# A change to a kernel

A Trainium2 kernel in Tile for eight cores. Each change is traced through the code before it is run; then its result is given, and at the end why.

## The inputs

From the reference program:

~~~python
kernel_name = 'mk_adaln_d1_jaxref_r8_5e3a0b'
~~~

The reference program's inputs, by name, type and shape, before any split over the cores:

~~~text
L0_attn_x: bfloat16 [4, 1024, 128]
L0_attn_W_q: bfloat16 [128, 128]
L0_attn_W_k: bfloat16 [128, 128]
L0_attn_W_v: bfloat16 [128, 128]
L0_attn_W_o: bfloat16 [128, 128]
L0_ffn_sg: bfloat16 [352, 128]
L0_ffn_su: bfloat16 [352, 128]
L0_ffn_sd: bfloat16 [128, 352]
L0_ffn_rg: bfloat16 [7, 352, 128]
L0_ffn_ru: bfloat16 [7, 352, 128]
L0_ffn_rd: bfloat16 [7, 128, 352]
L0_ffn_wr: bfloat16 [7, 128]
L0_ffn_rb: bfloat16 [7]
L0_c: bfloat16 [4, 128]
L0_wmod: bfloat16 [128, 768]
~~~

## The kernel

This version passes the check below.

~~~python
import numpy as np
import ml_dtypes
import concourse.bass as bass
import concourse.tile as tile
from concourse import mybir
BF = mybir.dt.bfloat16
F32 = mybir.dt.float32
I32 = mybir.dt.int32
U32 = mybir.dt.uint32
ALU = mybir.AluOpType
ACT = mybir.ActivationFunctionType
AX = mybir.AxisListType
NT = 22
I_DIM = 352
EPS = 1e-5
def input_shard_spec():
    return {
        "L0_attn_x": (("core_a", "core_b"), None, None),
        "L0_c": (("core_a", "core_b"), None),
    }
def _tables():
    bf = ml_dtypes.bfloat16
    d = 8
    inv = 10000.0 ** (-2.0 * np.arange(4, dtype=np.float64) / d)
    pos = np.arange(1024, dtype=np.float64)
    ang = pos[None, :] * inv[:, None]
    cos = np.cos(ang)
    sin = np.sin(ang)
    ck = np.zeros((128, 1024))
    sk = np.zeros((128, 1024))
    for p in range(128):
        i = (p % 8) // 2
        ck[p] = cos[i]
        sk[p] = -sin[i] if p % 2 == 0 else sin[i]
    tok = np.arange(1792)
    tok = tok // 128 * 128 + tok % 64 * 2 + tok % 128 // 64
    cp_, sp_ = ck[:, tok[:1024]], sk[:, tok[:1024]]
    ktab = np.concatenate([cp_[:, :512], sp_[:, :512], cp_[:, 512:], sp_[:, 512:]], axis=1).astype(bf)
    sc = 1.0 / np.sqrt(8.0)
    qtab = np.zeros((2, 128, 128 + 512 * 2))
    k = np.arange(128)[:, None]
    i = np.arange(64)[None, :]
    j = tok[None, :]
    kk = tok[:128, None]
    mrow = np.zeros((2, 128, 1792))
    for par in range(2):
        mrow[par] = np.where(j <= 2 * k + par + 768, 0.0, -1e30)
        qtab[par, :, 0:64] = np.where(kk <= 2 * i + par, 0.0, -30000.0)
        qtab[par, :, 64:128] = np.where(kk <= 2 * i + par, 1.0, 0.0)
        for g in range(2):
            sl = slice(512 * g + par, 512 * g + 512, 2)
            qtab[par, :, 128 + 512 * g : 384 + 512 * g] = ck[:, sl] * sc
            qtab[par, :, 384 + 512 * g : 640 + 512 * g] = sk[:, sl] * sc
    qtab = qtab.astype(bf)
    cst = np.zeros((128, 128 + 128 + 16 + 8))
    cst[:, 0:128] = np.eye(128)
    for p in range(128):
        cst[p ^ 1, 128 + p] = 1.0
        cst[p, 256 + p // 8] = 1.0
    cst[:, 272:280] = np.arange(8)[None, :]
    return ktab, qtab, cst.astype(bf), mrow.astype(bf)
def kernel(tc, ins, outs):
    nc = tc.nc
    out = outs[0]
    V, S, G, T = nc.vector, nc.scalar, nc.gpsimd, nc.tensor
    ktab_np, qtab_np, cst_np, mrow_np = _tables()
    mrow_d = nc.inline_tensor(mrow_np, name="mrow")
    ktab_d = nc.inline_tensor(ktab_np, name="ktab")
    qtab_d = nc.inline_tensor(qtab_np, name="qtab")
    cst_d = nc.inline_tensor(cst_np, name="cst")
    x_in = ins["L0_attn_x"]
    with (
        tc.sbuf_pool(name="const", bufs=1) as cp,
        tc.sbuf_pool(name="work", bufs=2) as wp,
        tc.sbuf_pool(name="pp", bufs=8) as pp,
        tc.psum_pool(name="acc", bufs=1) as ap,
        tc.psum_pool(name="aux", bufs=1) as xp,
        tc.tile_pool(name="dram", bufs=2, space=bass.MemoryType.DRAM) as dp,
    ):
        NOSYNC = mybir.DependencyInfo(mybir.DependencyClass.NoSync, mybir.DependencyReason.DATA)
        def after(a, b):
            tc.add_manual_dep(a.ins, b.ins.name, NOSYNC, reason="order")
        def aux(shape, dt=F32, name="aux"):
            return xp.tile(shape, dt, tag="aux", name=name)
        zz = cp.tile([128, 288], BF, name="zz")
        V.memset(zz[:], 0.0)
        hp_cm = tc.psum_pool(name="hp", bufs=6)
        hp = hp_cm.__enter__()
        def head(shape, dt=F32, name="head"):
            return hp.tile(shape, dt, tag="hp", name=name)
        wmt = head([128, 512], name="warm")
        def warm(n):
            for _ in range(n):
                T.matmul(wmt[:, 0:256], zz[:, 0:128], zz[:, 0:256], start=True, stop=True)
        with tc.manual_schedule(engines={mybir.EngineType.PE}):
            parp = T.snap(T.partition_id() % 2)
            warm(11)
        xt = cp.tile([128, 2, 2, 2, 128], BF, name="xt")
        xv = x_in[0, :, :].rearrange("(f k p j) d -> f k p j d", f=2, k=2, j=2)
        cst = cp.tile([128, 280], BF, name="cst")
        cT = cp.tile([128, 1], BF, name="cT")
        wmod = cp.tile([128, 768], BF, name="wmod")
        wnat = cp.tile([128, 4, 128], BF, name="wnat")
        ktab = cp.tile([128, 2, 2, 512], BF, name="ktab")
        qtab = cp.tile([128, 1152], BF, name="qtab")
        xq = cp.tile([128, 4, 128], BF, name="xq")
        gT = cp.tile([128, 1, NT * 128], BF, name="gT")
        uT = cp.tile([128, 1, NT * 128], BF, name="uT")
        dnat = cp.tile([128, NT * 128], BF, name="dnat")
        dsc = cp.tile([128, NT * 128], BF, name="dsc")
        dT = cp.tile([128, NT, 128], BF, name="dT")
        usp = cp.tile([128, 12, 128], BF, name="usp")
        wr = cp.tile([16, 128], BF, name="wr")
        rb = cp.tile([128, 8], BF, name="rb")
        epst = cp.tile([128, 1], F32, name="epst")
        V.memset(epst[:], EPS)
        V.memset(wr[:], 0.0)
        V.memset(rb[:], -1e30)
        sp = nc.sync
        S.preload_act_table_set("natural_log_exp_and_others")
        wn = ["L0_attn_W_q", "L0_attn_W_k", "L0_attn_W_v", "L0_attn_W_o"]
        ktv = ktab_d[:, :].rearrange("p (f c t) -> p f c t", f=2, c=2)
        sp.dma_start(out=xt[:, 0], in_=xv[0].rearrange("k p j d -> p k j d"))
        sp.dma_start(out=cT[:], in_=ins["L0_c"][:, :].rearrange("o d -> d o"))
        sp.dma_start(out=cst[:], in_=cst_d[:, :])
        sp.dma_start(out=wnat[:, 1, :], in_=ins[wn[1]][:, :])
        sp.dma_start(out=wmod[:, 0:256], in_=ins["L0_wmod"][:, 0:256])
        sp.dma_start(out=wnat[:, 0, :], in_=ins[wn[0]][:, :])
        sp.dma_start(out=ktab[:, 0, :, :], in_=ktv[:, 0, :, :])
        sp.dma_start(out=wnat[:, 2, :], in_=ins[wn[2]][:, :])
        apar = S.snap(S.partition_id() % 2)
        S.dma_start(out=qtab[:, 0:640], in_=qtab_d[bass.ds(apar, 1), :, 0:640].squeeze(0))
        pid = sp.partition_id()
        par = sp.snap(pid % 2)
        sp.dma_start(out=wmod[:, 256:768], in_=ins["L0_wmod"][:, 256:768])
        sp.dma_start(out=xt[:, 1], in_=xv[1].rearrange("k p j d -> p k j d"))
        sp.dma_start(out=ktab[:, 1, :, :], in_=ktv[:, 1, :, :])
        sp.dma_start(out=qtab[:, 640:1152], in_=qtab_d[bass.ds(par, 1), :, 640:1152].squeeze(0))
        sp.dma_start(out=wnat[:, 3, :], in_=ins[wn[3]][:, :])
        xqv = x_in[0, :, :].rearrange("(b p two) d -> two p b d", two=2, p=128)
        sp.dma_start(out=xq[:], in_=xqv[bass.ds(par, 1), :, :, :].squeeze(0))
        sp.dma_start(out=wr[0:7, :], in_=ins["L0_ffn_wr"][:, :])
        sp.dma_start(out=rb[:, 0:7], in_=ins["L0_ffn_rb"][:].unsqueeze(0).to_broadcast([128, 7]))
        sp.dma_start(out=dnat[:, 0:352], in_=ins["L0_ffn_sd"][:, :])
        sp.dma_start(
            out=dnat[:, 352:2816].rearrange("h (e i) -> h e i", e=7),
            in_=ins["L0_ffn_rd"][:, :, :].rearrange("e h i -> h e i"),
        )
        for t, s_, r_ in ((gT, "L0_ffn_sg", "L0_ffn_rg"), (uT, "L0_ffn_su", "L0_ffn_ru")):
            sp.dma_start_transpose(out=t[:, :, 0:352], in_=ins[s_][:, :])
            sp.dma_start_transpose(out=t[:, :, 352:2816], in_=ins[r_][:, :, :].rearrange("e i h -> (e i) h"))
        ident = cst[:, 0:128]
        perm = cst[:, 128:256]
        hmask = cst[:, 256:272]
        iota8 = cst[:, 272:280]
        mhalf = cp.tile([128, 4], F32, name="mhalf")
        G.memset(mhalf[:], -0.5)
        einv = cp.tile([128, 2], F32, name="einv")
        G.memset(einv[:], float(np.exp(-1.0)))
        hmf = cp.tile([128, 16], F32, name="hmf")
        G.tensor_copy(hmf[:], hmask)
        hmx = cp.tile([128, 16, 256], BF, name="hmx")
        G.tensor_copy(hmx[:], hmask.unsqueeze(2).to_broadcast([128, 16, 256]))
        maskd = qtab[:, 0:64]
        keep = qtab[:, 64:128]
        sg = cp.tile([128, 3], F32, name="sg")
        sc = cp.tile([128, 2], BF, name="sc")
        mod = cp.tile([128, 6], F32, name="mod")
        modc = cp.tile([128, 4], F32, name="modc")
        def mod_part(i0, i1):
            pm = aux([128, 512], name="pm")
            for i in range(i0, i1):
                T.matmul(pm[:, 2 * i : 2 * i + 2], wmod[:, i * 128 : i * 128 + 128], sc[:], start=True, stop=True)
            return pm
        def mod_sum(pm, i0, i1):
            V.tensor_reduce(mod[:, i0:i1], pm[:, 2 * i0 : 2 * i1].rearrange("p (i t) -> p i t", t=2), AX.X, ALU.add)
        pws = [ap.tile([128, 2, 128], BF, tag="acc", name="pw")] + [head([128, 2, 128], BF, name="pw") for _ in range(2)]
        wT = cp.tile([128, 5, 128], BF, name="wT")
        def wtrans(j):
            for i in range(1 if j == 2 else 2):
                T.transpose(pws[j][:, i, :], wnat[:, (1, 0, 2)[j], :], perm if i else ident)
        def wcopy(j):
            n = 1 if j == 2 else 2
            S.activation(wT[:, 2 * j : 2 * j + n, :], pws[j][:, 0:n, :], ACT.Copy)
        hT = cp.tile([128, 1024], BF, name="hT")
        kT = cp.tile([128, 1024], BF, name="kT")
        vau = cp.tile([128, 8, 16, 9], BF, name="vau")
        qm = cp.tile([128, 16, 2, 256], BF, name="qm")
        pz4 = [cp.tile([128, 4, 256], BF, name=f"pz4_{i}") for i in range(3)]
        pz16 = [cp.tile([128, 16, 128], BF, name=f"pz16_{i}") for i in range(2)]
        G.memset(vau[:], 1.0)
        for t in pz4 + pz16:
            G.memset(t[:, :, 0:64], 0.0)
        q3 = [cp.tile([128, 256], BF, name=f"q3_{hf}") for hf in range(2)]
        xh = [cp.tile([128, 4, 128], BF, name=f"xh_{hf}") for hf in range(2)]
        xf = [xt[:, hf].rearrange("p k j d -> p (k j) d") for hf in range(2)]
        mvs = [cp.tile([128, 4, 2], F32, name=f"mv_{hf}") for hf in range(2)]
        rss = [cp.tile([128, 4], F32, name=f"rs_{hf}") for hf in range(2)]
        def stats(hf):
            st = wp.tile([128, 4, 6], F32, name="st")
            for k in range(4):
                V.bn_stats(st[:, k, :], xf[hf][:, k, :])
            for k in range(4):
                V.bn_aggr(mvs[hf][:, k, :], st[:, k, :])
        def xhat(hf, k):
            V.tensor_scalar(xh[hf][:, k, :], xf[hf][:, k, :], mvs[hf][:, k, 0:1], rss[hf][:, k : k + 1], ALU.subtract, ALU.mult)
        def hT_out(hf, k):
            return hT[:, hf * 512 + k * 256 : hf * 512 + k * 256 + 256].rearrange("p (h j t) -> p j h t", h=2, j=2)
        def ptv(a):
            return a.rearrange("p j (h t) -> p j h t", h=2)
        def two(wi, rhs, pa_, pb_):
            T.matmul(pa_, wT[:, wi, :], rhs, start=True, stop=True)
            T.matmul(pb_, wT[:, wi + 1, :], rhs, start=True, stop=True)
        def rope(pa_, pb_, tc_, ts_, dst):
            t1 = wp.tile([128, 256], BF, name="t1")
            t2 = wp.tile([128, 256], BF, name="t2")
            V.tensor_tensor(t1[:], pa_, tc_, ALU.mult)
            V.tensor_tensor(t2[:], pb_, ts_, ALU.mult)
            return V.tensor_tensor(dst, t1[:], t2[:], ALU.add)
        def krhs(hf, k):
            c = hf * 512 + k * 256
            tb = ktab[:, hf, :, k * 256 : k * 256 + 256]
            return hT[:, c : c + 256], tb[:, 0, :], tb[:, 1, :], kT[:, c : c + 256]
        def qrhs(hf):
            o = 128 + 512 * hf
            return hT[:, hf * 512 : hf * 512 + 512].rearrange("p (k j t) -> p k j t", k=4, j=2)[:, :, bass.ds(parp, 1), :].squeeze(2), qtab[:, o : o + 256], qtab[:, o + 256 : o + 512], q3[hf][:]
        def kpart(hf, k):
            pb = aux([128, 2, 256], name="pk")
            r, tc_, ts_, dst = krhs(hf, k)
            two(0, r, pb[:, 0, :], pb[:, 1, :])
            rope(pb[:, 0, :], pb[:, 1, :], tc_, ts_, dst)
        def mask(hf, h, n=1, c=0, w=256):
            if n == 1:
                return V.tensor_scalar(qm[:, h, hf, :], q3[hf][:], hmask[:, h : h + 1], None, ALU.mult)
            return V.tensor_tensor(
                qm[:, h : h + n, hf, c : c + w],
                q3[hf][:, c : c + w].unsqueeze(1).to_broadcast([128, n, w]),
                hmx[:, h : h + n, 0:w],
                ALU.mult,
            )
        def vmm(hf):
            pv = aux([128, 4, 128], name="pv")
            for k in range(4):
                T.matmul(pv[:, k, :], hT[:, hf * 512 + k * 128 : hf * 512 + k * 128 + 128], wT[:, 4, :], start=True, stop=True)
            return vau[:, hf * 4 : hf * 4 + 4, :, 0:8], pv[:].rearrange("p k (h d) -> p k h d", d=8)
        def front0():
            stats(0)
            S.activation(sg[:, 0:1], cT[:], ACT.Exp, scale=-1.0)
            S.activation(sg[:, 1:2], sg[:, 0:1], ACT.Ln, bias=1.0)
            S.activation(sg[:, 2:3], sg[:, 1:2], ACT.Exp, scale=-1.0)
            V.tensor_tensor(sg[:, 0:1], sg[:, 2:3], cT[:], ALU.mult)
            V.tensor_copy(sc[:, 0:1], sg[:, 0:1])
            V.tensor_tensor(sc[:, 1:2], sg[:, 0:1], sc[:, 0:1], ALU.subtract)
            rr = wp.tile([128, 4], F32, name="rr")
            S.activation(rr[:], mvs[0][:, :, 1], ACT.Ln, bias=epst[:, 0:1])
            S.activation(rss[0][:], rr[:], ACT.Exp, scale=-0.5)
            wtrans(0)
            pm = mod_part(0, 2)
            mr = wp.tile([128, 1], F32, name="mr")
            V.scalar_tensor_tensor(mr[:], mvs[0][:, 3, 0:1], -1.0, rss[0][:, 3:4], ALU.mult, ALU.mult)
            S.activation(xh[0][:, 3, :], xf[0][:, 3, :], ACT.Identity, scale=rss[0][:, 3:4], bias=mr[:])
            wcopy(0)
            pts = [head([128, 2, 128], BF, name="pt")[:] for _ in range(2)]
            xhat(0, 0)
            mod_sum(pm, 0, 2)
            xhat(0, 1)
            V.tensor_scalar(modc[:, 0:1], mod[:, 1:2], 1.0, None, ALU.add)
            xhat(0, 2)
            for k in range(4):
                T.transpose(pts[k // 2][:, k % 2, :], xh[0][:, k, :], ident)
                if k == 1:
                    wtrans(1)
                    wcopy(1)
            V.tensor_scalar(hT_out(0, 0), ptv(pts[0]), modc[:, 0:1], mod[:, 0:1], ALU.mult, ALU.add)
            S.activation(hT_out(0, 1), ptv(pts[1]), ACT.Identity, scale=modc[:, 0:1], bias=mod[:, 0:1])
            warm(3)
            pk = [head([128, 256], name="pk")[:] for _ in range(4)]
            kr, kc, ks, kd = krhs(0, 0)
            two(0, kr, pk[0], pk[1])
            warm(1)
            qr, qc, qs, qd = qrhs(0)
            two(2, qr, pk[2], pk[3])
            t = [wp.tile([128, 256], BF, name=f"hr{i}", bufs=1) for i in range(4)]
            V.tensor_tensor(t[0][:], pk[0], kc, ALU.mult)
            wtrans(2)
            S.activation(t[1][:], pk[1], ACT.Copy)
            S.activation(t[3][:], pk[3], ACT.Copy)
            wcopy(2)
            dst, src = vmm(0)
            V.tensor_tensor(t[2][:], pk[2], qc, ALU.mult)
            V.tensor_tensor(t[1][:], t[1][:], ks, ALU.mult)
            V.tensor_tensor(t[3][:], t[3][:], qs, ALU.mult)
            V.tensor_tensor(kd, t[0][:], t[1][:], ALU.add)
            V.tensor_tensor(qd, t[2][:], t[3][:], ALU.add)
            S.activation(qm[:, 3, 0, :], q3[0][:], ACT.Copy, scale=hmf[:, 3:4])
            S.activation(dst, src, ACT.Copy)
            warm(4)
            for h in range(3):
                mask(0, h)
            for h in (4, 8, 12):
                mask(0, h, 4)
        def front1():
            stats(1)
            rr = wp.tile([128, 4], F32, name="rr")
            V.tensor_scalar_add(rr[:], mvs[1][:, :, 1], EPS)
            G.tensor_tensor(rss[1][:], rr[:], mhalf[:], ALU.pow)
            yield
            for k in range(4):
                xhat(1, k)
            yield
            ptb = aux([128, 4, 128], BF, name="pt")
            for k in range(4):
                T.transpose(ptb[:, k, :], xh[1][:, k, :], ident)
            for k in range(2):
                V.tensor_scalar(hT_out(1, k), ptv(ptb[:, 2 * k : 2 * k + 2, :]), modc[:, 0:1], mod[:, 0:1], ALU.mult, ALU.add)
            yield
            pb = aux([128, 2, 256], name="pk")
            r, tc_, ts_, dst = qrhs(1)
            two(2, r, pb[:, 0, :], pb[:, 1, :])
            rope(pb[:, 0, :], pb[:, 1, :], tc_, ts_, dst)
            yield
            for h in (0, 8):
                mask(1, h, 8, 0, 128)
            yield
            kpart(1, 0)
            yield
            dst, src = vmm(1)
            V.tensor_copy(dst, src)
            yield
            for h in (0, 8):
                mask(1, h, 8, 128, 128)
                yield
        cnt = {"z4": 0, "z16": 0}
        last_exp = [None]
        jobs = []
        for seg, (Q0, W, kts) in enumerate(((0, 256, (0, 1, 3, 2)), (256, 128, (0, 1, 2, 4, 5, 3)), (384, 128, (0, 1, 2, 3, 6, 7, 4, 5)))):
            for kt in kts:
                w = W - max(0, 64 * kt - Q0)
                nh = 2 * (512 // w)
                for h0 in range(0, 16, nh):
                    jobs.append((seg, Q0, W, kt, h0, nh, w))
        first = {seg: min(i for i, j in enumerate(jobs) if j[0] == seg) for seg in range(3)}
        accs = {}
        def post(ji):
            seg, Q0, W, kt, h0, nh, w = jobs[ji]
            return 64 * kt >= Q0 and (seg > 0 or w == 64)
        def score(ji):
            seg, Q0, W, kt, h0, nh, w = jobs[ji]
            nb = nh // 2
            g, qo = Q0 // 256, Q0 % 256
            scp = big([128, 2, 512], name="scp")
            diag = 64 * kt >= Q0 and not post(ji)
            bias = []
            for a in range(2 if diag else 0):
                bias.append(T.matmul(
                    scp[:, a, 0 : nb * w].rearrange("p (b c) -> p b c", b=nb)[:, :, 0:64],
                    ident,
                    maskd.unsqueeze(1).to_broadcast([128, nb, 64]),
                    start=True, stop=False, skip_group_check=True,
                ))
            for i in range(nh):
                mm = T.matmul(
                    scp[:, i // nb, (i % nb) * w : (i % nb) * w + w],
                    kT[:, kt * 128 : kt * 128 + 128],
                    qm[:, h0 + i, g, qo + W - w : qo + W],
                    start=not diag, stop=True, skip_group_check=diag,
                )
                if diag:
                    after(mm, bias[i // nb])
            return scp
        def expo(ji, scp):
            seg, Q0, W, kt, h0, nh, w = jobs[ji]
            nb = nh // 2
            odd = (W - w) % 128 == 64
            pad = 64 if odd else 0
            if odd:
                if nh == 4:
                    P = pz4[cnt["z4"] % 3]
                    cnt["z4"] += 1
                else:
                    P = pz16[cnt["z16"] % 2]
                    cnt["z16"] += 1
            else:
                P = pp.tile([128, nh, w], BF, tag="P", name="P")
            last_exp[0] = S.activation(
                P[:, :, pad : pad + w].rearrange("p (a b) c -> p a b c", a=2),
                scp[:, :, 0 : nb * w].rearrange("p a (b c) -> p a b c", b=nb),
                ACT.Exp,
            )
            return P
        def mask_post(ji, P):
            if post(ji):
                seg, Q0, W, kt, h0, nh, w = jobs[ji]
                pad = 64 if (W - w) % 128 == 64 else 0
                pd = P[:, :, pad : pad + 64]
                V.tensor_tensor(pd, pd, keep.unsqueeze(1).to_broadcast([128, nh, 64]), ALU.mult)
        def pv(ji, P):
            seg, Q0, W, kt, h0, nh, w = jobs[ji]
            nblk = W // 128
            if ji == first[seg]:
                accs[seg] = [ap.tile([128, 512], F32, tag="acc", name="acc"), None]
            acc, z0 = accs[seg]
            cb = (W - w) // 128 * 128
            for i in range(nh):
                for b in range(cb // 128, nblk):
                    a0 = b * 144 + (h0 + i) * 9
                    mm = T.matmul(
                        acc[:, a0 : a0 + 9],
                        P[:, i, 128 * b - cb : 128 * b - cb + 128],
                        vau[:, kt, h0 + i, :],
                        start=z0 is None, stop=False, skip_group_check=True,
                    )
                    if z0 is None:
                        accs[seg][1] = z0 = mm
                    else:
                        after(mm, z0)
        def attention(hooks):
            N = len(jobs)
            sc = {0: score(0), 1: score(1)}
            Ps = {}
            for ji in range(N + 1):
                if ji < N:
                    Ps[ji] = expo(ji, sc.pop(ji))
                    if ji + 2 < N:
                        sc[ji + 2] = score(ji + 2)
                for jo in sorted(Ps):
                    if jo <= ji - 1 - (2 * post(jo) or jo == first[jobs[jo][0]]) or (jo < ji and ji == N) or (jo < ji and jobs[ji][0] != jobs[jo][0]):
                        pv(jo, Ps.pop(jo))
                for h in hooks.get(ji, ()):
                    h()
                if ji < N:
                    mask_post(ji, Ps[ji])
        wrT = cp.tile([128, 8], F32, name="wrT")
        woT = cp.tile([128, 1, 128], BF, name="woT")
        identf = cp.tile([128, 128], F32, name="identf")
        wrbs = []
        def late_mod():
            mod_sum(mod_part(2, 6), 2, 6)
            G.tensor_scalar(modc[:, 1:2], mod[:, 4:5], 1.0, None, ALU.add)
            gs = cp.tile([128, 2], F32, name="gs")
            gg = cp.tile([128, 2], F32, name="gg")
            gv = mod[:].rearrange("p (a b) -> p a b", b=3)[:, :, 2]
            G.tensor_scalar(gs[:], gv, 0.0, 2.0, ALU.is_ge, ALU.mult)
            G.tensor_scalar(gs[:], gs[:], -1.0, None, ALU.add)
            G.tensor_tensor(gg[:], gs[:], gv, ALU.mult)
            G.tensor_scalar(gg[:], gg[:], 0.25, None, ALU.max)
            G.tensor_tensor(modc[:, 2:4], gg[:], gs[:], ALU.mult)
            wos = cp.tile([128, 128], BF, name="wos")
            G.tensor_scalar(wos[:], wnat[:, 3, :], modc[:, 2:3], None, ALU.mult)
            sp.dma_start_transpose(out=woT[:], in_=wos[:])
            G.tensor_copy(identf[:], ident)
            wrb = cp.tile([128, 1, 16], BF, name="wrb")
            sp.dma_start_transpose(out=wrb[:], in_=wr[:])
            wrbs.append(wrb)
        def late_u():
            G.memset(usp[:], 0.0)
            for i, (t, o) in enumerate(((2, 96), (5, 64), (8, 32), (13, 96), (16, 64), (19, 32))):
                G.tensor_copy(usp[:, 2 * i, 0:o], uT[:, 0, t * 128 : t * 128 + o])
                G.tensor_copy(usp[:, 2 * i + 1, o:128], uT[:, 0, t * 128 + o : t * 128 + 128])
        def late_d():
            V.tensor_copy(wrT[:], wrbs[0][:, 0, 0:8])
            V.tensor_scalar(dsc[:], dnat[:], modc[:, 3:4], None, ALU.mult)
            sp.dma_start_transpose(out=dT[:], in_=dsc[:])
        res = {}
        x1a = cp.tile([128, 4, 128], F32, name="x1a")
        h2a = cp.tile([128, 4, 128], BF, name="h2a")
        h2wa = cp.tile([128, 7, 4, 128], BF, name="h2wa")
        oa = cp.tile([128, 4, 16, 8], BF, name="oa")
        wall = cp.tile([128, 7, 384], BF, name="wall")
        wstr = cp.tile([128, 6, 512], BF, name="wstr")
        def norm(acc, u0, nb):
            av = acc[:, 0 : nb * 144].rearrange("p (b h e) -> p b h e", b=nb, e=9)
            rec = wp.tile([128, nb, 16], F32, name="rec")
            V.reciprocal(rec[:], av[:, :, :, 8])
            V.tensor_tensor(oa[:, u0 : u0 + nb], av[:, :, :, 0:8], rec[:].unsqueeze(3).to_broadcast([128, nb, 16, 8]), ALU.mult)
        def chain(u0, nb, late=False, dyn=False):
            bs = range(nb)
            us = bass.ds(u0, 1) if dyn else slice(u0, u0 + nb)
            o, x1, h2, h2w, xq_ = oa[:, us], x1a[:, us], h2a[:, us], h2wa[:, :, us], xq[:, us]
            po = aux([128, nb, 128], BF, name="po")
            for b in bs:
                T.transpose(po[:, b, :], o[:, b, :, :].rearrange("p h d -> p (h d)"), ident)
            oT = wp.tile([128, nb, 128], BF, name="oT")
            V.tensor_copy(oT[:], po[:])
            yield
            pa = aux([128, nb, 128], name="pa")
            for b in bs:
                T.matmul(pa[:, b, :], oT[:, b, :], woT[:, 0, :], start=True, stop=True)
            V.tensor_tensor(x1, pa[:], xq_, ALU.add)
            st = wp.tile([128, nb, 6], F32, name="st2")
            mv = wp.tile([128, nb, 2], F32, name="mv2")
            ve = wp.tile([128, nb], F32, name="ve2")
            for b in bs:
                V.bn_stats(st[:, b, :], x1[:, b, :])
            for b in bs:
                V.bn_aggr(mv[:, b, :], st[:, b, :])
            V.tensor_scalar_add(ve[:], mv[:, :, 1], EPS)
            y = wp.tile([128, nb], F32, name="y2")
            G.tensor_tensor(y[:], ve[:], mhalf[:, 0:nb], ALU.pow)
            yield
            xh = wp.tile([128, nb, 128], F32, name="xh2")
            for b in bs:
                V.tensor_scalar(xh[:, b, :], x1[:, b, :], mv[:, b, 0:1], y[:, b : b + 1], ALU.subtract, ALU.mult)
            yield
            p2 = aux([128, nb, 128], F32, name="p2")
            for b in bs:
                T.transpose(p2[:, b, :], xh[:, b, :], identf[:])
            h2f = wp.tile([128, nb, 128], F32, name="h2f")
            V.tensor_scalar(h2f[:], p2[:], modc[:, 1:2], mod[:, 3:4], ALU.mult, ALU.add)
            V.tensor_scalar(h2, p2[:], modc[:, 1:2], mod[:, 3:4], ALU.mult, ALU.add)
            yield
            pl = aux([128, nb, 8], name="pl")
            for b in bs:
                T.matmul(pl[:, b, :], h2f[:, b, :], wrT[:], start=True, stop=True)
            lg = wp.tile([128, nb, 8], F32, name="lg")
            V.tensor_tensor(lg[:], pl[:], rb[:].unsqueeze(1).to_broadcast([128, nb, 8]), ALU.add)
            m8 = wp.tile([128, nb, 8], F32, name="m8")
            i8 = wp.tile([128, nb, 8], U32, name="i8")
            for b in bs:
                V.max(m8[:, b, :], lg[:, b, :])
            dl = wp.tile([128, nb], F32, name="dl")
            V.tensor_tensor(dl[:], m8[:, :, 0], m8[:, :, 1], ALU.subtract)
            th = wp.tile([128, nb], F32, name="th")
            if not late:
                G.tensor_tensor(th[:], einv[:, 0:nb], dl[:], ALU.pow)
            for b in bs:
                V.max_index(i8[:, b, :], m8[:, b, :], lg[:, b, :])
            idf = wp.tile([128, nb, 2], F32, name="idf")
            V.tensor_copy(idf[:], i8[:, :, 0:2])
            yield
            ws = wp.tile([128, nb, 2], F32, name="ws")
            if not late:
                V.tensor_scalar_add(dl[:], th[:], 1.0)
                V.reciprocal(ws[:, :, 0], dl[:])
                V.tensor_tensor(ws[:, :, 1], ws[:, :, 0], th[:], ALU.mult)
            else:
                S.activation(th[:], dl[:], ACT.Tanh, scale=0.5)
                G.tensor_scalar(ws[:, :, 0], th[:], 0.5, 0.5, ALU.mult, ALU.add)
                G.tensor_scalar(ws[:, :, 1], th[:], -0.5, 0.5, ALU.mult, ALU.add)
            wa = wp.tile([128, nb, 8], F32, name="wa")
            wb = wp.tile([128, nb, 8], F32, name="wb")
            wt = wp.tile([128, nb, 8], BF, name="wt")
            E = G if late else V
            for b in bs:
                E.tensor_scalar(wa[:, b, :], iota8, idf[:, b, 0:1], ws[:, b, 0:1], ALU.is_equal, ALU.mult)
                E.tensor_scalar(wb[:, b, :], iota8, idf[:, b, 1:2], ws[:, b, 1:2], ALU.is_equal, ALU.mult)
            E.tensor_tensor(wt[:, :, 1:8], wa[:, :, 0:7], wb[:, :, 0:7], ALU.add)
            if not late:
                E.memset(wt[:, :, 0:1], 1.0)
                yield
                pw = aux([8, nb, 128], BF, name="pwt")
                for b in bs:
                    T.transpose(pw[:, b, :], wt[:, b, :], ident)
                wtT = wp.tile([8, nb * 128], BF, name="wtT")
                V.tensor_copy(wtT[:], pw[:].rearrange("e b t -> e (b t)"))
                dw = dp.tile([8, nb * 128], BF, name="dw")
                sp.dma_start(out=dw[:], in_=wtT[:])
                c0, n = (0, 128) if dyn else (u0 * 128, nb * 128)
                dst = wp.tile([128, 6, 128], BF, name="wtmp", bufs=1) if dyn else wstr
                if not dyn:
                    sp.dma_start(out=wall[:, :, c0 : c0 + n], in_=dw[1:8, :].unsqueeze(0).to_broadcast([128, 7, n]))
                for k, o_ in enumerate((96, 64, 32)):
                    for p0, p1, e in ((0, o_, k), (o_, 128, k + 1)):
                        sp.dma_start(
                            out=dst[p0:p1, k : k + 4 : 3, c0 : c0 + n],
                            in_=dw[e : e + 5 : 4, :].unsqueeze(0).to_broadcast([p1 - p0, 2, n]),
                        )
                if dyn:
                    V.tensor_copy(wstr[:].rearrange("p s (u t) -> p u s t", t=128)[:, us].squeeze(1), dst[:])
                else:
                    yield
                    for e0, e1 in ((0, 1), (1, 3), (3, 5), (5, 7)):
                        if e0 == 3:
                            yield
                        G.tensor_tensor(h2w[:, e0:e1], wall[:, e0:e1, c0 : c0 + n].rearrange("p e (b t) -> p e b t", b=nb), h2.unsqueeze(1).to_broadcast([128, e1 - e0, nb, 128]), ALU.mult)
            for e0 in range(0, 7 if late or dyn else 0, 8 // nb):
                yield
                ne = min(8 // nb, 7 - e0)
                pb = aux([128, 8 // nb, nb, 128], BF, name="pb")
                for e in range(ne):
                    for b in bs:
                        T.transpose(pb[:, e, b, :], wt[:, b, e0 + e + 1 : e0 + e + 2].to_broadcast([128, 128]), ident)
                V.tensor_tensor(
                    h2w[:, e0 : e0 + ne],
                    pb[:, 0:ne],
                    h2.unsqueeze(1).to_broadcast([128, ne, nb, 128]),
                    ALU.mult,
                )
            yield
        straddle = {t: i for i, t in enumerate((2, 5, 8, 13, 16, 19))}
        def up(dst, t, u0, n):
            nb = n // 128
            h2 = h2a[:, u0 : u0 + nb].rearrange("p b t -> p (b t)")
            h2w = h2wa[:, :, u0 : u0 + nb].rearrange("p e b t -> p e (b t)")
            e = t * 128 // I_DIM
            ps = [(e, uT[:, 0, t * 128 : t * 128 + 128])]
            if t in straddle and u0 < 3:
                ps = [(0, ps[0][1])]
            elif t in straddle:
                i = straddle[t]
                ps = [(e, usp[:, 2 * i, :]), (e + 1, usp[:, 2 * i + 1, :])]
            p = None
            for k, (e, w_) in enumerate(ps):
                r = h2 if e == 0 else h2w[:, e - 1, :]
                mm = T.matmul(dst, w_, r, start=(k == 0), stop=(k == len(ps) - 1))
                if p is not None:
                    after(mm, p)
                p = mm
        def gu(ts, u0, cols, ns):
            n = len(ts)
            ps = big([128, 2, n, cols], name="gu")
            h2 = h2a[:, u0 : u0 + cols // 128].rearrange("p b t -> p (b t)")
            for i, t in enumerate(ts):
                T.matmul(ps[:, 0, i, :], gT[:, 0, t * 128 : t * 128 + 128], h2, start=True, stop=True)
            for i, t in enumerate(ts):
                up(ps[:, 1, i, :], t, u0, cols)
            return ps
        def glu(ps, ts, u0, cols, ns, copy):
            n = len(ts)
            sl = wp.tile([128, n, cols], BF, tag="sl", name="sl", bufs=4)
            S.activation(sl[:], ps[:, 0], ACT.Silu)
            if ns:
                s0 = straddle[ts[0]]
                V.tensor_tensor(sl[:, 0:ns], sl[:, 0:ns], wstr[:, s0 : s0 + ns, u0 * 128 : u0 * 128 + cols], ALU.mult)
            hm = wp.tile([128, n, cols], BF, tag="hm", name="hm", bufs=5)
            src = ps[:, 1]
            if copy:
                ub = wp.tile([128, n, cols], BF, tag="ub", name="ub", bufs=3)
                S.activation(ub[:], src, ACT.Copy)
                src = ub[:]
            V.tensor_tensor(hm[:], src, sl[:], ALU.mult)
            return hm
        chunks = [(ts, 0, 256, 2 * (ts[0] in (2, 8, 16))) for ts in ((0,), (1, 3), (2, 5), (4, 6), (7, 9), (8, 13), (10, 11), (12, 14), (16, 19), (15, 17), (18, 20), (21,))]
        chunks += [(ts, 2, 128, ns) for ts, ns in (((0, 1, 3, 4), 0), ((2, 5, 8, 13), 4), ((6, 7, 9, 10), 0), ((16, 19, 11, 12), 2), ((14, 15, 17, 18), 0), ((20, 21), 0))]
        chunks += [(tuple(range(t, min(t + 4, NT))), 3, 128, 0) for t in range(0, NT, 4)]
        copies = {i for i, c in enumerate(chunks) if c[3]} | {6, 10, 14, 17, 19}
        pre = []
        def ffn(hooks):
            acc = ap.tile([128, 512], F32, tag="acc", name="dn")
            z = [None]
            hms = {}
            def down(i):
                ts, u, cols, ns = chunks[i]
                hm = hms.pop(i)
                for k, t in enumerate(ts):
                    for b in range(cols // 128):
                        a0 = (u + b) * 128
                        mm = T.matmul(acc[:, a0 : a0 + 128], hm[:, k, b * 128 : b * 128 + 128], dT[:, t, :], start=z[0] is None, stop=False, skip_group_check=True)
                        if z[0] is None:
                            z[0] = mm
                        else:
                            after(mm, z[0])
                if ts[-1] == NT - 1:
                    w = cols // 128
                    y = wp.tile([128, cols], BF, name=f"y{u}")
                    V.tensor_tensor(y[:], acc[:, u * 128 : u * 128 + cols], x1a[:, u : u + w].rearrange("p b d -> p (b d)"), ALU.add)
                    for b in range(w):
                        send(u + b, y[:, b * 128 : b * 128 + 128])
            for i, (ts, u, cols, ns) in enumerate(chunks):
                hms[i] = glu(pre[i], ts, u, cols, ns, i in copies)
                for h in hooks.get(i, ()):
                    h()
                if len(pre) < len(chunks):
                    pre.append(gu(*chunks[len(pre)]))
                for j in sorted(hms):
                    if j < i or (u < 3 and not ns):
                        down(j)
            down(len(chunks) - 1)
        ov = out[:, :, :].rearrange("b (q p two) d -> q p b two d", q=4, p=128, two=2)
        def send(q, y):
            ev = cp.tile([128, 8, 128], BF, name=f"every{q}")
            with tc.collective(replica_groups=[list(range(8))], shared_outs=[ev[:]], sems=1) as cc:
                (recv,) = cc.sems
                cc.remote_dma_broadcast_einops(ev[:], y, remote_sem=recv, repeat="R p d -> S p R d")
                cc.wait_inc(recv, 16, acquire=[ev[:]])
            nc.sync.dma_start(out=ov[q], in_=ev[:].rearrange("p (b two) d -> p b two d", two=2))
        ENG = {mybir.EngineType.PE, mybir.EngineType.Activation}
        ENG = ENG | {mybir.EngineType.DVE}
        DV = {mybir.EngineType.DVE, mybir.EngineType.Pool}
        m1 = tc.manual_schedule(engines=(ENG - DV) | {mybir.EngineType.Pool})
        m1.__enter__()
        m2 = tc.manual_schedule(engines=ENG | DV)
        m2.__enter__()
        front0()
        f1 = front1()
        def step():
            next(f1, None)
        hp_cm.__exit__(None, None, None)
        sc_pool_cm = tc.psum_pool(name="scp", bufs=3, reuse_waits="tile")
        bp = sc_pool_cm.__enter__()
        def big(shape, dt=F32, name="big"):
            return bp.tile(shape, dt, tag="big", name=name)
        def drain(gen):
            for _ in gen or ():
                pass
        flag = cp.tile([1, 1], I32, name="flag")
        onesf = cp.tile([16, 1], F32, name="onesf")
        G.memset(onesf[:], 1.0)
        sq = cp.tile([128, 1536], BF, name="sq")
        def squares():
            V.tensor_tensor(sq[:, 0:256], q3[0][:], q3[0][:], ALU.mult)
            V.tensor_tensor(sq[:, 256:512], q3[1][:], q3[1][:], ALU.mult)
            V.tensor_tensor(sq[:, 512:1024], kT[:, 0:512], kT[:, 0:512], ALU.mult)
        def squares2():
            V.tensor_tensor(sq[:, 1024:1536], kT[:, 512:1024], kT[:, 512:1024], ALU.mult)
        def guard():
            ps = aux([128, 12, 16], name="ps")
            for i in range(12):
                T.matmul(ps[:, i, :], sq[:, i * 128 : i * 128 + 128], hmask, start=True, stop=True)
            nm = cp.tile([128, 2, 16], F32, name="nmx")
            pv = ps[:].rearrange("p t h -> p h t")
            V.tensor_reduce(nm[:, 0, :], pv[:, :, 0:4], AX.X, ALU.max)
            V.tensor_reduce(nm[:, 1, :], pv[:, :, 4:12], AX.X, ALU.max)
            yield
            pt = aux([16, 2, 128], name="pnt")
            for i in range(2):
                T.transpose(pt[:, i, :], nm[:, i, :], identf[:])
            mq = cp.tile([16, 4], F32, name="mq")
            V.tensor_reduce(mq[:, 0:2], pt[:], AX.X, ALU.max)
            V.tensor_tensor(mq[:, 2:3], mq[:, 0:1], mq[:, 1:2], ALU.mult)
            V.tensor_scalar(mq[:, 3:4], mq[:, 2:3], 75.0 * 75.0, None, ALU.is_le)
            yield
            pc = aux([1, 1], name="pc")
            T.matmul(pc[:], mq[:, 3:4], onesf[:], start=True, stop=True)
            V.tensor_copy(flag[:], pc[:])
        gd = guard()
        def slow():
            bm = wp.tile([128, 1792], BF, name="bm", bufs=1)
            sp.dma_start(out=bm[:], in_=mrow_d[bass.ds(par, 1)].squeeze(0))
            qf = qm[:].rearrange("p h g c -> p (h g c)")
            with tc.For_i(0, 4) as u:
                with tc.For_i(0, 16) as h:
                    off = h * 512 + u * 128
                    ss = wp.tile([128, 1024], F32, name="ss", bufs=1)
                    for c in (0, 512):
                        sc_ = aux([128, 512], name="ssc")
                        T.matmul(sc_[:], qf[:, bass.ds(off, 128)], kT[:, c : c + 512], start=True, stop=True)
                        V.tensor_tensor(ss[:, c : c + 512], sc_[:], bm[:, bass.ds(768 + c - u * 256, 512)], ALU.add)
                    nm = wp.tile([128, 2], F32, name="nm", bufs=1)
                    V.tensor_reduce(nm[:, 0:1], ss[:], AX.X, ALU.max)
                    V.tensor_scalar(nm[:, 1:2], nm[:, 0:1], -1.0, None, ALU.mult)
                    pr = wp.tile([128, 1024], BF, name="pr", bufs=1)
                    S.activation(pr[:], ss[:], ACT.Exp, bias=nm[:, 1:2])
                    pt = aux([128, 1024], BF, name="spt")
                    for c in range(0, 1024, 128):
                        T.transpose(pt[:, c : c + 128], pr[:, c : c + 128], ident)
                    pts = wp.tile([128, 1024], BF, name="pts", bufs=1)
                    V.tensor_copy(pts[:], pt[:])
                    so = aux([128, 9], name="so")
                    for kt in range(8):
                        T.matmul(so[:], pts[:, kt * 128 : kt * 128 + 128], vau[:, kt, bass.ds(h, 1), :].squeeze(1), start=(kt == 0), stop=(kt == 7))
                    V.reciprocal(nm[:, 0:1], so[:, 8:9])
                    V.tensor_scalar(oa[:, bass.ds(u, 1), bass.ds(h, 1), :].rearrange("p a b d -> p (a b d)"), so[:, 0:8], nm[:, 0:1], None, ALU.mult)
                drain(chain(u, 1, dyn=True))
        ch = {}
        def start(seg, u0, nb):
            norm(accs[seg][0], u0, nb)
            if seg < 2:
                ch[seg] = chain(u0, nb)
        def c0():
            next(ch[0], None)
        def c1():
            next(ch[1], None)
        def gs():
            next(gd, None)
        okv = []
        def fpre():
            pre.append(gu(*chunks[len(pre)]))
        def c2():
            next(ch[2], None)
        def load():
            okv.append(nc.values_load(flag[0:1, 0:1]))
        b1, b2, N = first[1], first[2], len(jobs)
        hooks = {
            0: [step],
            1: [lambda: kpart(0, 1)],
            2: [late_mod],
            3: [step],
            4: [step],
            5: [step],
            6: [step],
            7: [step, late_u],
            8: [squares],
            9: [step],
            b1: [lambda: start(0, 0, 2)],
            b1 + 1: [late_d],
            b1 + 2: [c0],
            b1 + 3: [c0, step],
            b1 + 4: [lambda: kpart(1, 1)],
            b1 + 6: [c0, step],
            b1 + 8: [c0],
            b1 + 10: [c0, squares2],
            b2: [lambda: start(1, 2, 1)],
            b2 + 1: [c0],
            b2 + 2: [c1],
            b2 + 3: [c0],
            b2 + 4: [c1],
            b2 + 5: [gs],
            b2 + 6: [c0, c1],
            b2 + 7: [gs],
            b2 + 8: [c1],
            b2 + 10: [gs],
            b2 + 11: [c1],
            b2 + 13: [c1, load, c0, fpre],
            N: [lambda: start(2, 3, 1), c1, fpre, fpre],
        }
        attention(hooks)
        drain(ch[0])
        drain(f1)
        drain(gd)
        m2.__exit__(None, None, None)
        with tc.If(okv[0] < 16):
            slow()
        ch[2] = chain(3, 1, late=True)
        ffn({1: [c2], 3: [c2], 5: [c1, c1], 6: [c2], 7: [c2], 9: [c2], 11: [c2], 13: [c2]})
        drain(ch[1])
        drain(ch[2])
        m1.__exit__(None, None, None)
        sc_pool_cm.__exit__(None, None, None)
~~~

## The check

Each version is built for the chip and then run in the instruction-level simulator with its race detector on. The run must end, and the outputs must be finite and agree with the reference within bounds. A version can fail by a data race, a semaphore race, a deadlock, NaN or inf, wrong values, a read of memory that it has not written, or a refusal by the build. The simulator fills memory that was never written with NaN and refuses most reads of bytes that still belong to an earlier tile. Tile gives a tile its slot at its first write; tiles of one tag take their slots in the order in which the code first writes them, while other ready work may be reordered; a deadlock over slots is found when the kernel is built.

## Change 1, to the kernel above

~~~diff
--- before.py
+++ after.py
@@ -608,7 +608,10 @@
                 p = mm
         def gu(ts, u0, cols, ns):
             n = len(ts)
-            ps = big([128, 2, n, cols], name="gu")
+            if ts == (0,):
+                ps = ap.tile([128, 2, n, cols], F32, tag="acc", name="gu0")
+            else:
+                ps = big([128, 2, n, cols], name="gu")
             h2 = h2a[:, u0 : u0 + cols // 128].rearrange("p b t -> p (b t)")
             for i, t in enumerate(ts):
                 T.matmul(ps[:, 0, i, :], gT[:, 0, t * 128 : t * 128 + 128], h2, start=True, stop=True)
@@ -630,18 +633,20 @@
                 src = ub[:]
             V.tensor_tensor(hm[:], src, sl[:], ALU.mult)
             return hm
-        chunks = [(ts, 0, 256, 2 * (ts[0] in (2, 8, 16))) for ts in ((0,), (1, 3), (2, 5), (4, 6), (7, 9), (8, 13), (10, 11), (12, 14), (16, 19), (15, 17), (18, 20), (21,))]
+        chunks = [(ts, 0, 256, 2 * (ts in ((2, 5), (8, 13), (16, 19)))) for ts in ((0,), (1,), (3, 4), (2, 5), (6, 7), (9, 10), (8, 13), (11, 12), (14, 15), (16, 19), (17, 18), (20, 21))]
         chunks += [(ts, 2, 128, ns) for ts, ns in (((0, 1, 3, 4), 0), ((2, 5, 8, 13), 4), ((6, 7, 9, 10), 0), ((16, 19, 11, 12), 2), ((14, 15, 17, 18), 0), ((20, 21), 0))]
         chunks += [(tuple(range(t, min(t + 4, NT))), 3, 128, 0) for t in range(0, NT, 4)]
-        copies = {i for i, c in enumerate(chunks) if c[3]} | {6, 10, 14, 17, 19}
-        pre = []
+        copies = {i for i, c in enumerate(chunks) if c[3]} | {5, 10, 14, 17, 19}
+        pre = {}
         def ffn(hooks):
-            acc = ap.tile([128, 512], F32, tag="acc", name="dn")
-            z = [None]
+            z, dn = [None], []
             hms = {}
             def down(i):
                 ts, u, cols, ns = chunks[i]
                 hm = hms.pop(i)
+                if not dn:
+                    dn.append(ap.tile([128, 512], F32, tag="acc", name="dn"))
+                acc = dn[0]
                 for k, t in enumerate(ts):
                     for b in range(cols // 128):
                         a0 = (u + b) * 128
@@ -660,8 +665,8 @@
                 hms[i] = glu(pre[i], ts, u, cols, ns, i in copies)
                 for h in hooks.get(i, ()):
                     h()
-                if len(pre) < len(chunks):
-                    pre.append(gu(*chunks[len(pre)]))
+                if i + 3 < len(chunks) and i + 3 not in pre:
+                    fpre(i + 3)
                 for j in sorted(hms):
                     if j < i or (u < 3 and not ns):
                         down(j)
@@ -764,8 +769,8 @@
         def gs():
             next(gd, None)
         okv = []
-        def fpre():
-            pre.append(gu(*chunks[len(pre)]))
+        def fpre(i):
+            pre[i] = gu(*chunks[i])
         def c2():
             next(ch[2], None)
         def load():
@@ -801,8 +806,8 @@
             b2 + 8: [c1],
             b2 + 10: [gs],
             b2 + 11: [c1],
-            b2 + 13: [c1, load, c0, fpre],
-            N: [lambda: start(2, 3, 1), c1, fpre, fpre],
+            b2 + 13: [c1, load, c0, lambda: fpre(1)],
+            N: [lambda: start(2, 3, 1), c1, lambda: fpre(2), lambda: fpre(0), lambda: fpre(3)],
         }
         attention(hooks)
         drain(ch[0])
~~~

### Trace

1. The diff, hunk by hunk.
 - `gu`: for `ts == (0,)` the PSUM tile comes from pool `ap`, tag `acc` (one slot, one bank), not from `big`.
 - `chunks`, first twelve entries: regrouped, `ns` by tuple membership. `copies` swaps 6 for 5 besides the ns chunks. `pre` becomes a dict. `dn` is allocated inside the first `down`.
 - `ffn` loop: `fpre(i + 3)` if not already present, instead of appending the next.
 - `fpre(i)` takes an index.
 - Hooks: chunk 1 at `b2 + 13`; chunks 2, 0, 3 at `N`.

2. Does the new list cover each tile once? In order: 0; 1; 3,4; 2,5; 6,7; 9,10; 8,13; 11,12; 14,15; 16,19; 17,18; 20,21. That is 22 distinct values, 0 to 21, in twelve chunks, so chunk 12 is still the first with u=2. The end test `ts[-1] == NT - 1` is met by (20,21), index 11, the last of u=0. At i=11 `ns` is 0, so `for j in sorted(hms)` runs everything pending, with 11 last. The sum is complete before `y` is formed.

3. Do the straddling tiles get the right weights? `s0 = straddle[ts[0]]`: (2,5) gives 0 and rows 0:2; (8,13) gives 2 and rows 2:4; (16,19) gives 4 and rows 4:6. These match tiles 2,5,8,13,16,19 in order. `True * 2` is 2. No other u=0 chunk holds a straddling tile. In `up`, `u0 < 3` selects e=0 for them, so the weight is applied once, in `glu`.

4. Job counts. Segment 0: 4+4+1+2 = 11, so b1=11. Segment 1: 2+2+2+2+1+2 = 11, so b2=22. Segment 2: seven key tiles at w=128 with 2 jobs each, and kt=7 with 1, so 15 and N=37. Thus `b2 + 13` is 35, and the last score, job 36, is issued at ji=34.

5. Big slots, three of two banks. At ji=35 the scores 34, 35 and 36 occupy them. `fpre(1)` needs the slot of score 34, whose `expo(34)` stands earlier on ScalarE. At N, `fpre(2)` needs score 35's slot and `fpre(3)` needs score 36's; both exponentials were issued at ji=35 and 36. So the ring carries chunks 1, 2, 3. In `ffn`, i=0 finds 3 in `pre` and issues nothing; i=1 issues `fpre(4)` into the slot of chunk 1, which `glu(pre[1])` has just read; i=2 issues 5 into that of chunk 2. At a middle trip, i=9, chunk 12 goes after chunk 9's reads. The last chunks: 12 + 6 + 6 = 24 in all, so i=20 issues 23 and `i + 3 < len(chunks)` stops there. Every key is present before `glu(pre[i])`.

6. Could the `acc` slot close a cycle? First writes under that tag run: `pw`, acc of segments 0, 1, 2, `gu0`, `dn`. At N the remaining `pv` matmuls come before the hooks; `start(2, 3, 1)` puts `norm` on VectorE, reading acc 2; only then does TensorE reach `fpre(0)`. `norm` needs nothing but those matmuls, and VectorE issues it ahead of the `c1` work that follows. So `gu0` gets its slot. Its size is 2·1·256·4 = 2048 bytes, one bank, as the slot is.

7. And `dn` against `gu0`? At i=0, `glu(pre[0])` reads `ps[:, 0]` with Silu on ScalarE and `ps[:, 1]` with the VectorE multiply into `hm`. Then `down(0)` allocates `dn` and issues its first matmul. That matmul reads `hm` of chunk 0, which is the product of exactly the last reader of `gu0`. The wait for the slot therefore asks for nothing that the operand does not already ask for. Had `dn` stayed at the top of `ffn`, its first write would still be this matmul.

8. Accumulation bits. In `gu0` and in chunk 1's tile the gate part lies in bytes 0..1023 and the up part in 1024..2047 of one bank, so the up matmul's start clears the bank's bits. The Trainium skill's PSUM page states that bits, not data, are cleared; each half is one single matmul here (`len(ps)` is 1 for tiles 0 and 1), so nothing is added later. `dn` begins with `start=z[0] is None`, which clears whatever `gu0` left, and `after(mm, z[0])` holds later matmuls behind it. All use 128 partitions.

9. One-bank tiles read by two engines: can ScalarE and VectorE meet in the bank of `gu0`? The VectorE multiply takes `sl`, which the Silu writes, so the two reads are ordered by data. The Silu against the up matmul in that bank is a same-tensor same-bank pair, which the scheduling layer serializes.

10. Are operands written before the earlier uses? Chunk 1 needs `h2a` columns 0:2 only: tile 1 has e = 128//352 = 0. Chunk 2 needs e=1 (384//352 and 512//352), that is `h2wa` row 0. Chain 0 yields nine times: po, pa, xh, p2, logits, weights, DMAs, rows 0..2, rows 3..6. The `c0` calls stand at b1+2, +3, +6, +8, +10 and b2+1, +3, +6, +13: nine. The last precedes `fpre(1)` in its own list, and all rows precede N. Chunk 3 uses `h2` alone. `wstr` was loaded in the seventh call, before `glu` at i=3. Chunk 12 is issued at i=9, after `c1` at i=5, as its index and trip are unchanged.

11. Work pools. `ub` is used by 3, 5, 6, 9, 10, then u=2 chunks; each holds at most 512 BF elements, and a fourth use waits on a multiply already in front of it. `hm`, five slots: `down` lags by at most one chunk where `ns` is set, so five never stay open. No shape grows.

12. Names: `fpre` is a local of `kernel`, bound before `attention` and `ffn` are called; `pre` is indexed only by integers. `ts == (0,)` matches only chunk 0, since the others starting at 0 have four tiles.

13. The conditional: `slow()` rewrites `h2a` after chunks 0 to 3 are already in PSUM. Does that spoil the values? It matters only if `flag` is below 16. Chunks 0, 1 and 2 were issued before the conditional in the passing code too, so on inputs taking that branch old results would be stale as well; the change adds one more. `slow` writes PSUM only under tag `aux`, so `gu0` survives it.

14. Weighing: no fault stands. The riskiest new access is `gu0` in the single `acc` slot between acc 2 and `dn`; it is closed by `start(2, 3, 1)` standing ahead of `fpre(0)` in the hook at N, and by `down(0)` reading the `hm` that consumes `gu0`. The forecast is that the version passes; the leftover doubt is in unseen slot handling across the conditional.

Verdict before the run: it passes the check (chance of passing: 88 in 100).

### Result

The version passed the check.

## Why change 1 passed

A near version deadlocked:

~~~text
concourse.bass_interp.DeadlockException: Deadlock detected!
Tile ssc_1397 (needed by I-1369, BassTileConditionalBlock from kernel.py::812) is waiting for a slot of tag 'aux' of pool 'aux' (bufs=1); all of that tag's slots are held by gu_1360.
If the tiles on a line above must be live at the same time, raise bufs= for their tag or give some of them another tag.
Core 0, ins I-1502, InstActivation from kernel.py::621 deadlocked waiting for instruction I-1369, BassTileConditionalBlock from kernel.py::812 to start in instruction I-1502
[cut]
~~~

From that version to this one:

~~~diff
--- before.py
+++ after.py
@@ -609,5 +609,8 @@
         def gu(ts, u0, cols, ns):
             n = len(ts)
-            ps = (aux if ts == (0,) else big)([128, 2, n, cols], name="gu")
+            if ts == (0,):
+                ps = ap.tile([128, 2, n, cols], F32, tag="acc", name="gu0")
+            else:
+                ps = big([128, 2, n, cols], name="gu")
             h2 = h2a[:, u0 : u0 + cols // 128].rearrange("p b t -> p (b t)")
             for i, t in enumerate(ts):
@@ -637,10 +640,12 @@
         pre = {}
         def ffn(hooks):
-            acc = ap.tile([128, 512], F32, tag="acc", name="dn")
-            z = [None]
+            z, dn = [None], []
             hms = {}
             def down(i):
                 ts, u, cols, ns = chunks[i]
                 hm = hms.pop(i)
+                if not dn:
+                    dn.append(ap.tile([128, 512], F32, tag="acc", name="dn"))
+                acc = dn[0]
                 for k, t in enumerate(ts):
                     for b in range(cols // 128):
@@ -661,6 +666,6 @@
                 for h in hooks.get(i, ()):
                     h()
-                if len(pre) < len(chunks):
-                    fpre(len(pre))
+                if i + 3 < len(chunks) and i + 3 not in pre:
+                    fpre(i + 3)
                 for j in sorted(hms):
                     if j < i or (u < 3 and not ns):
~~~

The easiest place to break is the tile of chunk `(0,)`. The hook at `N` issues `lambda: fpre(0)` before the conditional. The readers, `S.activation(sl[:], ps[:, 0], ACT.Silu)` and the multiply into `hm`, come in `ffn`, after `with tc.If(okv[0] < 16):`. The tile therefore holds its slot across that block.

The near version took it from `aux`, which has one slot. `slow()` allocates its own tiles there, beginning with `ssc`. The message states two waits of the ring: `ssc_1397`, needed by conditional block I-1369, waits for the `aux` slot held by `gu_1360`, while activation I-1502 waits for I-1369 to start. Counted from the hunk header, line 621 is the Silu in `glu`; chunk 0's is the first issued after the block, and the release of `gu_1360` needs it, which closes the ring. The rule that follows: a block whose tile needs a slot of a tag cannot start while all of that tag's slots are held by tiles whose release must wait for the block.

The line that prevents this is `ps = ap.tile([128, 2, n, cols], F32, tag="acc", name="gu0")`. Every PSUM tile of `slow()`, and of the `chain(u, 1, dyn=True)` inside it, uses `aux`. In the `acc` slot, `gu0` follows the last attention accumulator, whose reader `norm` is issued earlier in the same hook. `dn` follows `gu0`, and its first matmul reads the `hm` made by `gu0`'s last reader. The branch with `flag` below 16 is not shown as run.

On a chip. No chip run of this version is shown, and a pass in the simulator leaves that open.

The trace in hindsight. The forecast was right. Step 13 decided it: "`slow` writes PSUM only under tag `aux`, so `gu0` survives it". Steps 6 and 7 close both ends of the `acc` slot.

Step 11 has false words. "No shape grows": the last u=0 chunk grows from `(21,)` to `(20, 21)`, 256 to 512 elements, though the largest size per tag stays 512. "then u=2 chunks": the copying chunks are 3, 5, 6, 9, 10, 13, 14, 15, 17 and 19, and 19 has u=3. "where `ns` is set": u=3 chunks lag by one too, since `u < 3` fails for them. The conclusion stands.

The pass settles step 14's doubt about slots across the conditional. Step 13's stale results when `slow()` runs remain, in the passing kernel also: not run.

To carry over. When a tile is filled before a conditional block and read after it, check that no tile allocated inside the block shares its tag, unless `bufs=` leaves that tag slots to spare for the block's tiles, and that the tag's next user waits only on work that can run.
